# A change to a kernel

A Trainium2 kernel in Tile for eight cores. Each change is traced through the code before it is run; then its result is given, and at the end why.

## The inputs

From the reference program:

~~~python
kernel_name = 'mk_conv_seq_d1_conv_nhwc512_91566b'
~~~

The reference program's inputs, by name, type and shape, before any split over the cores:

~~~text
x: bfloat16 [8, 30, 30, 512]
L0_conv_w_q: bfloat16 [512, 512]
L0_conv_b_q: bfloat16 [512]
L0_conv_w_k: bfloat16 [512, 512]
L0_conv_b_k: bfloat16 [512]
L0_conv_w_v: bfloat16 [512, 512]
L0_conv_b_v: bfloat16 [512]
L0_conv_w_o: bfloat16 [512, 512]
L0_conv_b_o: bfloat16 [512]
L0_conv_dist_bias: bfloat16 [60, 8]
L0_conv_dir_bias: bfloat16 [16, 8]
L0_conv_ln1_g: bfloat16 [512]
L0_conv_ln1_b: bfloat16 [512]
L0_conv_w1: bfloat16 [512, 2048]
L0_conv_b1: bfloat16 [2048]
L0_conv_w2: bfloat16 [2048, 512]
L0_conv_b2: bfloat16 [512]
L0_conv_ln2_g: bfloat16 [512]
L0_conv_ln2_b: bfloat16 [512]
~~~

## The kernel

This version passes the check below.

~~~python
import numpy as np
import ml_dtypes
import concourse.bass as bass
import concourse.tile as tile
from concourse import mybir
from concourse.replica_groups import get_cc_xor_peer_info
BF = mybir.dt.bfloat16
F32 = mybir.dt.float32
AF = mybir.ActivationFunctionType
ALU = mybir.AluOpType
AX = mybir.AxisListType
G = 30
S = G * G
D = 512
NH = 8
DK = 64
FF = 2048
EPS = 1e-5
KT = 120
NKT = 8
SP = KT * NKT
BL = 450
OFF = (0, 128, 256, 322)
PITCH = 60
TR = 62
TN = TR * PITCH
ML = 43 * PITCH
QT = 90
MLQ = 30 * PITCH
BIAS_MAX = 8.0
INV_MIN, INV_MAX = 4e-31, 1.1e26
MW = 2592
GOOD = 2 * 128 * 64 + 2 * 76 * NH
def input_shard_spec():
    return {"x": (("core_a", "core_b", "hbm"), None, None, None)}
def _one_hot_bias_table(sign):
    a = np.arange(TR)[:, None]
    b = np.arange(PITCH)[None, :]
    dh = sign * (a - 29) + 0 * b
    dw = sign * (b - 29) + 0 * a
    dist = np.sqrt(dh.astype(np.float64) ** 2 + dw.astype(np.float64) ** 2)
    di = np.minimum(dist.astype(np.int64), 59)
    ang = np.arctan2(dh.astype(np.float64), dw.astype(np.float64)) + np.pi
    ri = (ang / (2.0 * np.pi) * 16.0).astype(np.int64) % 16
    ri = np.where((dh == 0) & (dw == 0), 0, ri)
    ok = (np.abs(dh) < G) & (np.abs(dw) < G)
    oh = np.zeros((76, TR, PITCH), np.float32)
    for i in range(TR):
        for j in range(PITCH):
            if ok[i, j]:
                oh[di[i, j], i, j] = 1.0
                oh[60 + ri[i, j], i, j] = 1.0
    return oh.reshape(76, TN).astype(ml_dtypes.bfloat16)
def kernel(tc, ins, outs):
    nc = tc.nc
    with (
        tc.sbuf_pool(name="const", bufs=1) as cp,
        tc.sbuf_pool(name="big", bufs=1) as bp,
        tc.sbuf_pool(name="lap", bufs=1) as lp,
        tc.sbuf_pool(name="lap2", bufs=1) as l2,
        tc.sbuf_pool(name="work", bufs=2) as wp,
        tc.sbuf_pool(name="small", bufs=4) as sp,
        tc.psum_pool(name="psS", bufs=3) as psS,
        tc.psum_pool(name="psM", bufs=1) as psM,
        tc.manual_schedule(engines={mybir.EngineType.PE, mybir.EngineType.SP}),
    ):
        _body(tc, nc, ins, outs, cp, bp, lp, l2, wp, sp, psS, psM)
def _body(tc, nc, ins, outs, cp, bp, lp, l2, wp, sp, psS, psM):
    x = ins["x"].rearrange("b h w d -> (b h w) d")
    out = outs[0].rearrange("b h w d -> b (h w) d")
    W = {k[len("L0_conv_"):]: v for k, v in ins.items() if k != "x"}
    onehot_d = nc.inline_tensor(_one_hot_bias_table(1), "bias_onehot")
    onehot_q_d = nc.inline_tensor(_one_hot_bias_table(-1), "bias_onehot_by_query")
    ident_d = nc.inline_tensor(np.eye(128, dtype=np.float32).astype(ml_dtypes.bfloat16), "ident128")
    tab_d = nc.dram_tensor("bias_exp_table", [NH, TN], BF)
    tabq_d = nc.dram_tensor("bias_table_by_query", [NH, TN], F32)
    ctx_d = nc.dram_tensor("ctx_rows", [S, D], BF)
    ident = cp.tile([128, 128], BF, name="ident")
    nc.scalar.dma_start(ident[:], ident_d[:])
    xs = lp.tile([KT, NKT, D], BF, name="xs", offset=0)
    for t in (0, 2, 4):
        nc.sync.dma_start(xs[:, t:t + 2, :], x[t * KT:(t + 2) * KT, :].rearrange("(t p) d -> p t d", p=KT))
    warm = cp.tile([128, 512], BF, name="warm")
    nc.vector.memset(warm[:], 0.0)
    def weight(pool, name, n, **kw):
        w = pool.tile([128, W[name].shape[0] // 128, n], BF, name="t_" + name, **kw)
        return w, W[name][:, :].rearrange("(k p) n -> p k n", p=128)
    wq, wq_d = weight(lp, "w_q", D, offset=24576)
    wk, wk_d = weight(lp, "w_k", D, offset=28672)
    wv, wv_d = weight(lp, "w_v", D, offset=32768)
    wo, wo_d = weight(bp, "w_o", D)
    w1, w1_d = weight(bp, "w1", FF)
    oh = lp.tile([76, TN], BF, name="oh", offset=8192)
    nc.scalar.dma_start(wq[:, :, 0:128], wq_d[:, :, 0:128])
    nc.gpsimd.dma_start(wk[:, :, 0:128], wk_d[:, :, 0:128])
    nc.sync.dma_start(oh[:], onehot_d[:])
    nc.sync.dma_start(xs[:, 6, :], x[6 * KT:7 * KT, :])
    nc.sync.dma_start(xs[0:60, 7, :], x[7 * KT:S, :])
    nc.sync.dma_start(wv[:], wv_d)
    tabs = cp.tile([76, NH], BF, name="tabs")
    def colvec(v):
        return v[:].rearrange("(n p) -> p n", p=128)
    casts = []
    def vec128(name, n, eng):
        raw = cp.tile([128, n], BF, name=name + "_r")
        eng.dma_start(raw[:], colvec(W[name]))
        v = cp.tile([128, n], F32, name=name + "_c")
        casts.append(lambda: nc.gpsimd.tensor_copy(v[:], raw[:]))
        return v
    def row128(name, eng):
        v = cp.tile([128, D], BF, name=name + "_b")
        h = W[name][:]
        eng.dma_start(v[:], bass.AP(h.tensor, h.offset, [[0, 128], [1, D]]))
        return v
    bqk = cp.tile([128, 2, 4], BF, name="bqk")
    nc.gpsimd.dma_start(bqk[:, 0, :], colvec(W["b_q"]))
    nc.gpsimd.dma_start(bqk[:, 1, :], colvec(W["b_k"]))
    nc.scalar.dma_start(tabs[0:60, :], W["dist_bias"][:, :])
    nc.scalar.dma_start(tabs[60:76, :], W["dir_bias"][:, :])
    bv = row128("b_v", nc.sync)
    nc.sync.dma_start(wq[:, :, 128:D], wq_d[:, :, 128:D])
    nc.sync.dma_start(wk[:, :, 128:D], wk_d[:, :, 128:D])
    bqs = cp.tile([128, 4], F32, name="bqs")
    bk = cp.tile([128, 4], F32, name="bk")
    KK = l2.tile([128, 4, SP], BF, name="KK", offset=0)
    Q = l2.tile([128, 4, S], BF, name="Q", offset=7680)
    VA = l2.tile([KT, NKT, NH, DK + 1], BF, name="VA", offset=14880)
    nc.vector.memset(KK[:, :, S:SP], 0.0)
    nc.gpsimd.memset(VA[:, 7, :, :], 0.0)
    nc.gpsimd.memset(VA[:, 0:7, :, DK:DK + 1], 1.0)
    nc.gpsimd.memset(VA[0:60, 7, :, DK:DK + 1], 1.0)
    eps = cp.tile([128, 1], F32, name="eps")
    nc.gpsimd.memset(eps[:], EPS)
    powm = cp.tile([128, 1], F32, name="powm")
    nc.gpsimd.memset(powm[:], -0.5)
    ones = cp.tile([KT, KT], F32, name="ones")
    nc.vector.memset(ones[:], -1.0 / KT)
    xT = lp.tile([128, 4, S], BF, name="xT", offset=36864)
    def keep_warm(n):
        ps = psS.tile([128, 2, 512], F32, name="ps_w", tag="s")
        for _ in range(n):
            nc.tensor.matmul(ps[:, 0, :], warm[:, 0:128], warm[:], start=True, stop=True)
    start = tc.manual_schedule(engines={mybir.EngineType.Activation, mybir.EngineType.DVE, mybir.EngineType.Pool})
    start.__enter__()
    keep_warm(5)
    def x_transposed(t):
        n = KT if t < 7 else 60
        if t % 4 < 2 or t > 3:
            ps = psM.tile([128, 4, 128], BF, name="ps_t", tag="mm" if t % 2 == 0 else "c")
        else:
            ps = psS.tile([128, 4, 128], BF, name="ps_t2", tag="s")
        for k in range(4):
            nc.tensor.transpose(ps[:, k, 0:n], xs[0:n, t, k * 128:(k + 1) * 128], ident[0:n, 0:n])
        dst, src = xT[:, :, t * KT:t * KT + n], ps[:, :, 0:n]
        nc.vector.tensor_copy(dst, src)
    nshift = cp.tile([KT, 4], F32, name="nshift")
    def proj_q(p, b):
        c = slice(b * BL, (b + 1) * BL)
        ps = psM.tile([128, 512], F32, name="ps_q", tag="mm")
        for k in range(4):
            nc.tensor.matmul(ps[:, 0:BL], wq[:, k, p * 128:(p + 1) * 128], xT[:, k, c], start=(k == 0), stop=(k == 3))
        with tc.high_priority():
            nc.vector.tensor_scalar(Q[:, p, c], ps[:, 0:BL], 0.125, bqs[:, p:p + 1], ALU.mult, ALU.add)
    def proj_k(p, b):
        c = slice(b * BL, (b + 1) * BL)
        if p == 0 and b == 0:
            ps = psS.tile([128, 512], F32, name="ps_k0", tag="s")
        else:
            ps = psM.tile([128, 512], F32, name="ps_k", tag="mm")
        for k in range(4):
            nc.tensor.matmul(ps[:, 0:BL], wk[:, k, p * 128:(p + 1) * 128], xT[:, k, c], start=(k == 0), stop=(k == 3))
        with tc.high_priority():
            nc.vector.tensor_scalar_add(KK[:, p, c], ps[:, 0:BL], bk[:, p:p + 1])
    top = {}
    def shift_max(p):
        top[p] = sp.tile([KT, 1], F32, name="cs", tag="cs")
        ps = psS.tile([128, 2, 512], F32, name="ps_e", tag="s")
        for e in range(2):
            r = slice(64 * e, 64 * e + 64)
            nc.tensor.matmul(ps[0:KT, e, 0:128], KK[r, p, KT:2 * KT], Q[r, p, 0:128], start=True, stop=True)
        with tc.high_priority():
            nc.vector.tensor_reduce(top[p][:], ps[0:KT, :, 0:128], AX.XY, ALU.max)
    def shift_mean(p):
        if p == 0:
            ps = psS.tile([128, 512], F32, name="ps_c0", tag="s")
        else:
            ps = psM.tile([128, 512], F32, name="ps_c", tag="c")
        nc.tensor.matmul(ps[0:KT, 0:1], ones[:], top[p][:], start=True, stop=True)
        with tc.high_priority():
            nc.vector.tensor_copy(nshift[:, p:p + 1], ps[0:KT, 0:1])
    def v_tiles(t, p, m=2):
        c = slice(p * 128, (p + 1) * 128)
        ps = psM.tile([128, 4, 128], F32, name="ps_v", tag="mm")
        for s in range(m):
            n = KT if t + s < 7 else 60
            for k in range(4):
                nc.tensor.matmul(ps[0:n, s, :], xT[:, k, (t + s) * KT:(t + s) * KT + n], wv[:, k, c],
                                 start=(k == 0), stop=(k == 3))
        b = bv[:, c]
        for n, w in ((KT, slice(0, m)),) if t + m < 8 else ((KT, slice(0, m - 1)), (60, slice(m - 1, m))):
            nt = w.stop - w.start
            nc.vector.tensor_tensor(VA[0:n, t + w.start:t + w.stop, 2 * p:2 * p + 2, 0:DK],
                                    ps[0:n, w, :].rearrange("p t (h d) -> p t h d", h=2),
                                    bass.AP(b.tensor, b.offset, [[b.ap[0][0], n], [0, nt], [DK, 2], [1, DK]]), ALU.add)
    te = lp.tile([NH, TN], BF, name="te", offset=16384)
    def bias_table(c):
        ps = psS.tile([128, 2, 512], F32, name="ps_b", tag="s")
        for s in range(2):
            o = (2 * c + s) * 465
            nc.tensor.matmul(ps[0:NH, s, 0:465], tabs[:], oh[:, o:o + 465], start=True, stop=True)
        nc.scalar.activation(te[:, 2 * c * 465:(2 * c + 2) * 465].rearrange("h (s n) -> h s n", s=2),
                             ps[0:NH, :, 0:465], AF.Exp)
    for t in range(4):
        x_transposed(t)
    nc.vector.tensor_scalar_mul(bqs[:], bqk[:, 0, :], 0.125)
    nc.vector.tensor_copy(bk[:], bqk[:, 1, :])
    proj_q(0, 0)
    proj_k(0, 0)
    x_transposed(4)
    x_transposed(5)
    shift_max(0)
    bias_table(0)
    bias_table(1)
    x_transposed(6)
    shift_mean(0)
    x_transposed(7)
    bias_table(2)
    bias_table(3)
    good = cp.tile([128, 4], F32, name="good")
    nc.gpsimd.memset(good[:], 0.0)
    junk = cp.tile([128, 64], BF, name="junk")
    def count_good(c, v, lim, op):
        np_, nf = v.shape
        nc.vector.tensor_scalar(junk[0:np_, 0:nf], v, lim, None, op, ALU.add, accum_out=good[0:np_, c:c + 1])
    count_good(0, tabs[:], -BIAS_MAX, ALU.is_ge)
    count_good(1, tabs[:], BIAS_MAX, ALU.is_le)
    nc.sync.dma_start(tab_d[:], te[:])
    th = tab_d[:]
    def bias_tile(p, b):
        m = l2.tile([KT, 2, MW], BF, name="M", tag="M", offset=23200, bufs=2)
        first = 15 * PITCH * (1 - b)
        for e in range(2):
            nc.sync.dma_start(m[:, e, 0:ML], bass.AP(th.tensor, th.offset + (2 * p + e) * TN + first,
                                                     [[PITCH, 4], [1, G], [1, ML]]))
        return m
    RL = cp.tile([128, 16, 4], F32, name="RL")
    last = {}
    def scores(n, t):
        p, b = units[n]
        ps = psS.tile([128, 2, 512], F32, name="ps_s", tag="s")
        for e in range(2):
            r = slice(64 * e, 64 * e + 64)
            nc.tensor.matmul(ps[0:KT, e, 0:BL], KK[r, p, t * KT:(t + 1) * KT], Q[r, p, b * BL:(b + 1) * BL],
                             start=True, stop=True)
        last["ps"] = ps
        return ps
    def weigh(n, t, ps, P, m):
        p, b = units[n]
        pv = P[:, :, t, :]
        nc.scalar.activation(pv, ps[0:KT, :, 0:BL], AF.Exp, bias=nshift[:, p:p + 1])
        o0 = (4 * t + 14) * PITCH + 29
        mv = bass.AP(m.tensor, m.offset + o0, [list(m.ap[0]), [MW, 2], [-PITCH, 15], [-1, G]])
        p4 = pv.rearrange("p e (a c) -> p e a c", c=G)
        eng = nc.gpsimd if t in ((1, 3, 5) if 0 < n < 6 else (1, 5) if n < 7 else ()) else nc.vector
        mults.append((n, lambda: eng.tensor_tensor(p4, p4, mv, ALU.mult)))
    mults = []
    def flush(keep=0):
        while len(mults) > keep:
            mults.pop(0)[1]()
    def group(n, g, P, m):
        pss = [scores(n, t) for t in (2 * g, 2 * g + 1)]
        for t, ps in zip((2 * g, 2 * g + 1), pss):
            weigh(n, t, ps, P, m)
    ctx = bp.tile([128, 8, D], BF, name="ctx")
    pend = []
    def drain(n_, pool=psM, tag="c"):
        for _ in range(n_):
            if not pend:
                return
            C, b, h, P, i = pend.pop(0)
            if C[0] is None:
                C[0] = pool.tile([128, 4, DK + 1], F32, name="C", tag=tag)
            o = OFF[i]
            c = C[0]
            for t in range(NKT):
                nc.tensor.matmul(c[:, i, :], P[:, h % 2, t, o:o + 128], VA[:, t, h, :], start=(t == 0), stop=(t == NKT - 1))
            if i == 3:
                r = RL[:, b * 8 + h, :]
                rb = bass.AP(r.tensor, r.offset, [list(r.ap[0]), list(r.ap[1]), [0, DK]])
                with tc.high_priority():
                    nc.vector.reciprocal(r, c[:, :, DK])
                    nc.vector.tensor_tensor(ctx[:, 4 * b:4 * b + 4, h * DK:(h + 1) * DK], c[:, :, 0:DK], rb, ALU.mult)
    def layer_norm_stats(y, act=False):
        st = sp.tile([128, 6], F32, name="st", tag="st")
        nc.vector.bn_stats(st[:], y)
        mv = sp.tile([128, 2], F32, name="mv", tag="mv")
        nc.vector.bn_aggr(mv[:], st[:])
        rs = sp.tile([128, 1], F32, name="rs", tag="rs")
        if act:
            nc.scalar.activation(rs[:], mv[:, 1:2], AF.Sqrt, bias=eps[:])
            nc.vector.reciprocal(rs[:], rs[:])
        else:
            nc.gpsimd.tensor_scalar_add(rs[:], mv[:, 1:2], EPS)
            nc.gpsimd.tensor_tensor(rs[:], rs[:], powm[:], ALU.pow)
        return mv, rs
    z1 = l2.tile([128, 8, D], BF, name="z1", offset=72736)
    res = l2.tile([128, 8, D], BF, name="res", offset=80928)
    aT = bp.tile([128, 4, S], BF, name="aT")
    xr = bp.tile([128, 8, D], BF, name="xr")
    cTs = [wp.tile([128, 4, 128], BF, name="cT%d" % i, bufs=1) for i in range(4)]
    def oproj_t(j, eng):
        ps = psM.tile([128, 2, 4, 128], BF, name="ps_ct", tag="mm" if j % 4 == 0 and j == 0 or j == 6 else "c")
        for e in range(2):
            for k in range(4):
                nc.tensor.transpose(ps[:, e, k, :], ctx[:, j + e, k * 128:(k + 1) * 128], ident[:])
        if eng is not None:
            for e in range(2):
                oproj_c(j, e, ps, eng)
        return ps
    def oproj_c(j, e, ps, eng):
        if eng is nc.vector:
            with tc.high_priority():
                nc.vector.tensor_copy(cTs[(j + e) % 4][:], ps[:, e, :, :])
        else:
            nc.scalar.activation(cTs[(j + e) % 4][:], ps[:, e, :, :], AF.Copy)
    def oproj_m(j, pool, tag, add=False):
        oproj_ln(j, oproj_mm(j, pool, tag, add))
    def oproj_mm(j, pool, tag, add=False):
        y = pool.tile([128, 512], F32, name="ps_o", tag=tag)
        if not add:
            nc.tensor.matmul(y[:], ident[:], xr[:, j, :], start=True, stop=False)
        for k in range(4):
            nc.tensor.matmul(y[:], cTs[j % 4][:, k, :], wo[:, k, :], start=(add and k == 0), stop=(k == 3))
        if add:
            ys = wp.tile([128, D], F32, name="y", tag="y")
            nc.vector.tensor_tensor(ys[:], y[:], xr[:, j, :], ALU.add)
            return ys
        return y
    def oproj_ln(j, y):
        with tc.high_priority():
            mv, rs = layer_norm_stats(y[:])
            nm = sp.tile([128, 1], F32, name="nmr", tag="nmr")
            nc.gpsimd.tensor_scalar(nm[:], mv[:, 0:1], rs[:], -1.0, ALU.mult, ALU.mult)
            nc.scalar.activation(z1[:, j, :], y[:], AF.Identity, bias=nm[:], scale=rs[:])
    def residual(b):
        for j in range(4 * b, 4 * b + 4):
            nc.vector.tensor_tensor(res[:, j, :], z1[:, j, :], vecs["g1r"][:], ALU.mult)
            nc.vector.tensor_tensor(res[:, j, :], res[:, j, :], vecs["b12"][:], ALU.add)
    def to_features(b, ks=range(4)):
        for k in ks:
            ps = psS.tile([128, 512], BF, name="ps_at", tag="s")
            for i, o in enumerate(OFF):
                nc.tensor.transpose(ps[:, o:o + 128], z1[:, 4 * b + i, k * 128:(k + 1) * 128], ident[:])
            if b == 0 and k % 2 == 0:
                nc.scalar.activation(aT[:, k, b * BL:(b + 1) * BL], ps[:, 0:BL], AF.Identity,
                                     bias=vecs["b1l"][:, k:k + 1], scale=vecs["g1"][:, k:k + 1])
            else:
                with tc.high_priority():
                    nc.vector.tensor_scalar(aT[:, k, b * BL:(b + 1) * BL], ps[:, 0:BL], vecs["g1"][:, k:k + 1],
                                            vecs["b1l"][:, k:k + 1], ALU.mult, ALU.add)
    def ffn1_mm(b, f, ps=None):
        if ps is None:
            ps = psS.tile([128, 2, 512], F32, name="ps_h", tag="s")
        for e in range(2):
            for k in range(4):
                nc.tensor.matmul(ps[:, e, 0:BL], w1[:, k, (f + e) * 128:(f + e + 1) * 128], aT[:, k, b * BL:(b + 1) * BL],
                                 start=(k == 0), stop=(k == 3))
        return ps
    def ffn1_act(hT, f, ps):
        for e in range(2):
            nc.scalar.activation(hT[:, f + e, :], ps[:, e, 0:BL], AF.Gelu, bias=vecs["bf1"][:, f + e:f + e + 1])
    def ffn1(b, hT, f):
        ffn1_act(hT, f, ffn1_mm(b, f))
    def ffn2(hT, j):
        o = OFF[j % 4]
        if j == 7:
            return ffn2_last(hT, j)
        ps = psM.tile([128, 512], F32, name="ps_f", tag="mm" if j % 2 else "c")
        for f in range(16):
            nc.tensor.matmul(ps[:], hT[:, f, o:o + 128], w2[:, f, :], start=(f == 0), stop=(f == 15))
        y = wp.tile([128, D], F32, name="y2", tag="y")
        nc.vector.tensor_tensor(y[:], ps[:], res[:, j, :], ALU.add)
        mv, rs = layer_norm_stats(y[:], act=j >= 4)
        nc.vector.scalar_tensor_tensor(y[:], y[:], mv[:, 0:1], vecs["g2r"][:], ALU.subtract, ALU.mult)
        fin = z1[:, j, :]
        nc.vector.scalar_tensor_tensor(fin, y[:], rs[:], vecs["b2l"][:], ALU.mult, ALU.add)
        return fin
    def ffn2_last(hT, j):
        o = OFF[j % 4]
        y = wp.tile([128, D], F32, name="y2", tag="y")
        st = sp.tile([128, 2, 6], F32, name="st2", tag="st2")
        for e in range(2):
            c = slice(256 * e, 256 * e + 256)
            ps = psS.tile([128, 256], F32, name="ps_l", tag="s")
            for f in range(16):
                nc.tensor.matmul(ps[:], hT[:, f, o:o + 128], w2[:, f, c], start=(f == 0), stop=(f == 15))
            nc.vector.tensor_tensor(y[:, c], ps[:], res[:, j, c], ALU.add)
            nc.vector.bn_stats(st[:, e, :], y[:, c])
        mv = sp.tile([128, 2], F32, name="mv", tag="mv")
        nc.vector.bn_aggr(mv[:], st[:])
        rs = sp.tile([128, 1], F32, name="rs", tag="rs")
        nc.scalar.activation(rs[:], mv[:, 1:2], AF.Sqrt, bias=eps[:])
        nc.vector.reciprocal(rs[:], rs[:])
        nc.vector.scalar_tensor_tensor(y[:], y[:], mv[:, 0:1], vecs["g2r"][:], ALU.subtract, ALU.mult)
        fin = z1[:, j, :]
        nc.vector.scalar_tensor_tensor(fin, y[:], rs[:], vecs["b2l"][:], ALU.mult, ALU.add)
        return fin
    vecs = {}
    def load_vecs():
        for k_, n in (("bo", "b_o"), ("g1r", "ln1_g"), ("b1r", "ln1_b"), ("b2", "b2"), ("g2r", "ln2_g"), ("b2l", "ln2_b")):
            vecs[k_] = row128(n, nc.sync)
        vecs["g1"] = vec128("ln1_g", 4, nc.sync)
        vecs["b1l"] = vec128("ln1_b", 4, nc.sync)
        vecs["bf1"] = vec128("b1", 16, nc.sync)
        vecs["b12"] = cp.tile([128, D], BF, name="b12")
        casts.append(lambda: nc.gpsimd.tensor_tensor(vecs["b12"][:], vecs["b1r"][:], vecs["b2"][:], ALU.add))
    def load_xr(b):
        nc.sync.dma_start(xr[:, 4 * b:4 * b + 3, :], x[b * BL:b * BL + 384, :].rearrange("(t p) d -> p t d", p=128))
        nc.sync.dma_start(xr[:, 4 * b + 3, :], x[b * BL + OFF[3]:b * BL + OFF[3] + 128, :])
    def add_bo(j):
        nc.gpsimd.tensor_tensor(xr[:, j, :], xr[:, j, :], vecs["bo"][:], ALU.add)
    LAG = {0: 9, 1: 9, 2: 9, 3: 9, 4: 6, 5: 4, 6: 5, 7: 3, 8: 3, 9: 4, 10: 4, 11: 3, 12: 2, 13: 1}
    units = [(p, b) for p in range(4) for b in range(2)]
    fill = {}
    def at(n, f, *a):
        fill.setdefault(n, []).append((f, a))
    for n, f, *a in (
            (0, proj_k, 0, 1), (1, v_tiles, 0, 0, 4), (2, proj_q, 0, 1), (3, v_tiles, 4, 0, 4),
            (4, proj_q, 1, 0), (5, proj_k, 1, 0), (6, shift_max, 1), (6, v_tiles, 0, 1, 4), (7, shift_mean, 1), (7, proj_k, 1, 1),
            (9, v_tiles, 4, 1), (10, proj_q, 1, 1), (11, v_tiles, 6, 1), (12, proj_q, 2, 0), (13, proj_k, 2, 0),
            (14, shift_max, 2), (14, v_tiles, 0, 2), (15, shift_mean, 2), (15, proj_k, 2, 1),
            (17, v_tiles, 2, 2), (18, proj_q, 2, 1), (19, v_tiles, 4, 2), (20, proj_q, 3, 0), (21, proj_k, 3, 0),
            (22, shift_max, 3), (22, v_tiles, 6, 2), (23, shift_mean, 3), (23, proj_k, 3, 1),
            (25, v_tiles, 0, 3), (26, proj_q, 3, 1), (27, v_tiles, 2, 3), (28, v_tiles, 4, 3), (29, v_tiles, 6, 3)):
        at((n, 1), f, *a)
    AV = {8: (4, 0), 9: (3, 0), 10: (1, 0), 11: (3, 0), 12: (1, 0), 13: (1, 0), 14: (3, 0),
          16: (4, 0), 17: (3, 0), 18: (1, 0), 19: (3, 0), 20: (1, 0), 21: (1, 0), 22: (3, 0),
          24: (4, 0), 25: (3, 0), 26: (1, 0), 27: (3, 0), 28: (1, 2), 29: (2, 0), 30: (0, 4)}
    w2 = None
    Ms = {}
    for n in range(2):
        Ms[n] = bias_tile(*units[n])
    load_vecs()
    for n, (p, b) in enumerate(units):
        if n not in Ms:
            Ms[n] = bias_tile(p, b)
        if n == 2:
            load_xr(0)
            load_xr(1)
        if n in (3, 4):
            for k in (2 * n - 6, 2 * n - 5):
                nc.sync.dma_start(w1[:, k, :], w1_d[:, k, :])
        if n == 5:
            nc.sync.dma_start(wo[:], wo_d)
        if n == 7:
            w2, w2_d = weight(lp, "w2", D, offset=24576)
        P = l2.tile([KT, 2, NKT, BL], BF, name="P%d" % (n % 3), tag="P%d" % (n % 3), offset=43936 + 14400 * (n % 3), bufs=1)
        for g in range(4 if n < 7 else 3):
            group(n, g, P, Ms[n][:])
            before, behind = AV.get(4 * n + g, (0, 0))
            drain(before)
            for f, a in fill.pop((4 * n + g, 1), ()):
                f(*a)
            drain(behind)
            flush(LAG.get(4 * n + g, 0))
            if casts and 4 * n + g == 10:
                for f in casts:
                    f()
            for j in {15: (0,), 19: (1,), 23: (2,), 25: (3,), 27: (4,), 28: (5, 6), 29: (7,)}.get(4 * n + g, ()):
                add_bo(j)
            if n == 7 and g == 0:
                nc.sync.dma_start(w2[:], w2_d)
        for e in range(2):
            C = [None]
            pend.extend((C, b, 2 * p + e, P, i) for i in range(4))
    halves = cp.tile([128, 2], F32, name="halves")
    nc.gpsimd.memset(halves[:], 0.0)
    for e in range(2):
        nc.gpsimd.memset(halves[64 * e:64 * e + 64, e:e + 1], 1.0)
    one1 = cp.tile([128, 1], F32, name="one1")
    nc.gpsimd.memset(one1[:], 1.0)
    gl = sp.tile([1, 1], F32, name="gl")
    h0 = lp.tile([128, 16, BL], BF, name="hT0", offset=0)
    s6 = scores(7, 6)
    drain(4)
    s7 = scores(7, 7)
    t0 = oproj_t(0, None)
    t2 = oproj_t(2, None)
    for e in range(2):
        oproj_c(0, e, t0, nc.vector)
    weigh(7, 6, s6, P, Ms[7][:])
    flush()
    oproj_c(2, 0, t2, nc.vector)
    weigh(7, 7, s7, P, Ms[7][:])
    flush()
    oproj_c(2, 1, t2, nc.vector)
    nc.scalar.activation(gl[:], last["ps"][0:1, 0, 0:1], AF.Gelu)
    for j in range(3):
        oproj_m(j, psS, "s")
    drain(4)
    drain(4, psM, "mm")
    oproj_m(3, psS, "s")
    t4 = oproj_t(4, nc.vector)
    t6 = oproj_t(6, nc.scalar)
    m4 = oproj_mm(4, psM, "c")
    to_features(0)
    m5 = oproj_mm(5, psM, "mm")
    rl_all = RL[:].rearrange("p a b -> p (a b)")
    count_good(2, rl_all, INV_MIN, ALU.is_ge)
    count_good(3, rl_all, INV_MAX, ALU.is_le)
    def exact_attention():
        ohq = lp.tile([76, TN], BF, name="ohq", offset=14432)
        nc.sync.dma_start(ohq[:], onehot_q_d[:])
        tq = l2.tile([NH, TN], F32, name="tq", offset=43936)
        for c in range(4):
            ps = psS.tile([128, 2, 512], F32, name="ps_bq", tag="s")
            for s in range(2):
                o = (2 * c + s) * 465
                nc.tensor.matmul(ps[0:NH, s, 0:465], tabs[:], ohq[:, o:o + 465], start=True, stop=True)
            nc.vector.tensor_copy(tq[:, 2 * c * 465:(2 * c + 2) * 465].rearrange("h (s n) -> h s n", s=2),
                                  ps[0:NH, :, 0:465])
        nc.sync.dma_start(tabq_d[:], tq[:])
        tqh = tabq_d[:]
        with tc.For_i(0, 4) as pair, tc.For_i(0, 2) as odd, tc.For_i(0, S // QT) as t:
            mq = l2.tile([QT, MLQ], F32, name="mq", offset=23200)
            sc = l2.tile([QT, S], F32, name="sc", offset=30400)
            pr = l2.tile([QT, S], BF, name="pr", offset=34016)
            pT = l2.tile([KT, NKT, QT], BF, name="pT", offset=35840)
            cf = l2.tile([QT, DK], BF, name="cf", offset=37280)
            kh = l2.tile([128, S], BF, name="kh", offset=37440)
            qh = l2.tile([128, QT], BF, name="qh", offset=39264)
            qm = l2.tile([128, QT], BF, name="qm", offset=39456)
            vh = l2.tile([KT, NKT, DK + 1], BF, name="vh", offset=39680)
            hm = l2.tile([128, 1], F32, name="hm", offset=40736)
            h = pair * 2 + odd
            nc.sync.dma_start(mq[:], bass.AP(tqh.tensor, tqh.offset + h * TN + t * (3 * PITCH),
                                             [[PITCH, 3], [1, G], [1, MLQ]]))
            nc.sync.dma_start(kh[:], KK[:, bass.ds(pair, 1), 0:S].rearrange("p o s -> p (o s)"))
            nc.sync.dma_start(qh[:], Q[:, bass.ds(pair, 1), bass.ds(t * QT, QT)].rearrange("p o s -> p (o s)"))
            nc.sync.dma_start(hm[:], halves[:, bass.ds(odd, 1)])
            nc.vector.tensor_scalar(qm[:], qh[:], hm[:], None, ALU.mult)
            nc.sync.dma_start(vh[:], VA[:, :, bass.ds(h, 1), :].rearrange("p t o d -> p t (o d)"))
            ps = psS.tile([128, 2, 512], F32, name="ps_x", tag="s")
            for s in range(2):
                nc.tensor.matmul(ps[0:QT, s, 0:BL], qm[:], kh[:, s * BL:(s + 1) * BL], start=True, stop=True)
            m = mq[:]
            for s in range(2):
                o0 = (29 - 15 * s) * PITCH + 29
                mv = bass.AP(m.tensor, m.offset + o0, [list(m.ap[0]), [-PITCH, 15], [-1, G]])
                nc.vector.tensor_tensor(sc[:, s * BL:(s + 1) * BL].rearrange("p (a c) -> p a c", c=G),
                                        ps[0:QT, s, 0:BL].rearrange("p (a c) -> p a c", c=G), mv, ALU.add)
            nm = sp.tile([QT, 1], F32, name="nm", tag="nm")
            nc.vector.tensor_reduce(nm[:], sc[:], AX.X, ALU.max, negate=True)
            nc.scalar.activation(pr[:], sc[:], AF.Exp, bias=nm[:])
            pt = psM.tile([128, NKT, 128], BF, name="ps_p", tag="mm")
            for c in range(NKT):
                w = KT if c < 7 else 60
                nc.tensor.transpose(pt[0:w, c, 0:QT], pr[:, c * KT:c * KT + w], ident[0:QT, 0:QT])
            nc.vector.tensor_copy(pT[:, 0:7, :], pt[0:KT, 0:7, 0:QT])
            nc.vector.tensor_copy(pT[0:60, 7, :], pt[0:60, 7, 0:QT])
            av = psM.tile([128, DK + 1], F32, name="ps_av", tag="c")
            for c in range(NKT):
                w = KT if c < 7 else 60
                nc.tensor.matmul(av[0:QT, :], pT[0:w, c, :], vh[0:w, c, :], start=(c == 0), stop=(c == NKT - 1))
            rl = sp.tile([QT, 1], F32, name="rlx", tag="rlx")
            nc.vector.reciprocal(rl[:], av[0:QT, DK:DK + 1])
            nc.vector.tensor_scalar(cf[:], av[0:QT, 0:DK], rl[:], None, ALU.mult)
            nc.sync.dma_start(ctx_d[bass.ds(t * QT, QT), bass.ds(h * DK, DK)], cf[:])
        for b in range(2):
            for i, o in enumerate(OFF):
                nc.sync.dma_start(ctx[:, 4 * b + i, :], ctx_d[b * BL + o:b * BL + o + 128, :])
    ps = psS.tile([128, 512], F32, name="ps_g", tag="s")
    nc.tensor.matmul(ps[0:1, 0:4], one1[:], good[:], start=True, stop=True)
    cnt = cp.tile([1, 1], F32, name="cnt")
    nc.vector.tensor_reduce(cnt[:], ps[0:1, 0:4], AX.X, ALU.add)
    cnti = cp.tile([1, 1], mybir.dt.int32, name="cnti")
    nc.vector.tensor_copy(cnti[:], cnt[:])
    oproj_ln(4, m4)
    oproj_ln(5, m5)
    start.__exit__(None, None, None)
    ffn1(0, h0, 0)
    ph = ffn1_mm(0, 2)
    ET = mybir.EngineType
    safe = nc.values_load(cnti[0:1, 0:1], engines=[ET.PE, ET.Activation, ET.DVE, ET.SP, ET.Pool])
    with tc.If(safe < GOOD, preferred_fallthrough_block=True):
        exact_attention()
        for j in range(0, 4, 2):
            oproj_t(j, nc.vector)
            oproj_m(j, psS, "s")
            oproj_m(j + 1, psS, "s")
        oproj_t(4, nc.vector)
        oproj_t(6, nc.vector)
        oproj_m(4, psM, "c")
        oproj_m(5, psM, "mm")
        to_features(0)
        ffn1(0, h0, 0)
        ffn1_mm(0, 2, ph)
    ffn1_act(h0, 2, ph)
    land = l2.tile([128, 8, 7, D], BF, name="land", offset=0)
    h1 = l2.tile([128, 16, BL], BF, name="hT1", offset=57344)
    with tc.collective(replica_groups=[list(range(8))], shared_outs=[land[:]], sems=8) as cc:
        def send(j, fin):
            lo = 62 if j % 4 == 3 else 0
            r0 = (j // 4) * BL + OFF[j % 4]
            total = sum(bin(get_cc_xor_peer_info(r, r).peer_dma_mask).count("1") for r in range(1, 8))
            for arm in tc.SwitchCoreId([ET.Pool, ET.SP], n=128):
                rank = arm.logical % 8
                if rank:
                    to = get_cc_xor_peer_info(arm.logical, rank, node_id_4=arm.node_id_4)
                    cc.remote_dma(land[lo:128, j, rank - 1, :], fin[lo:128, :], remote_sem=cc.sems[j], pid=to.peer_pid,
                                  routing_id=to.peer_routing_id, dma_engine_mask=to.peer_dma_mask)
                else:
                    cc.wait_entry_barrier(synchronizes=[land[:, j, :, :]])
                    cc.wait_inc(cc.sems[j], total, acquire=[land[:, j, :, :]])
                    nc.sync.dma_start(out[1:8, r0 + lo:r0 + 128, :].rearrange("r p d -> p r d"), land[lo:128, j, :, :])
        def own_rows(j):
            lo = 62 if j % 4 == 3 else 0
            r0 = (j // 4) * BL + OFF[j % 4]
            nc.scalar.dma_start(out[0, r0 + lo:r0 + 128, :], z1[lo:128, j, :])
        oproj_m(6, psM, "c", True)
        ffn1(0, h0, 4)
        oproj_m(7, psM, "mm", True)
        ffn1(0, h0, 6)
        for f in range(8, 16, 2):
            ffn1(0, h0, f)
        residual(0)
        for i in range(4):
            send(i, ffn2(h0, i))
            if i == 0:
                residual(1)
            if i < 2:
                to_features(1, (2 * i, 2 * i + 1))
        for f in range(0, 16, 2):
            ffn1(1, h1, f)
        for i in range(4):
            fin = ffn2(h1, i + 4)
            own_rows(i)
            send(4 + i, fin)
        for i in range(4):
            own_rows(4 + i)
~~~

## The check

Each version is built for the chip and then run in the instruction-level simulator with its race detector on. The run must end, and the outputs must be finite and agree with the reference within bounds. A version can fail by a data race, a semaphore race, a deadlock, NaN or inf, wrong values, a read of memory that it has not written, or a refusal by the build. The simulator fills memory that was never written with NaN and refuses most reads of bytes that still belong to an earlier tile. Tile gives a tile its slot at its first write; tiles of one tag take their slots in the order in which the code first writes them, while other ready work may be reordered; a deadlock over slots is found when the kernel is built.

## Change 1, to the kernel above

~~~diff
--- before.py
+++ after.py
@@ -143,6 +143,8 @@
     start = tc.manual_schedule(engines={mybir.EngineType.Activation, mybir.EngineType.DVE, mybir.EngineType.Pool})
     start.__enter__()
     keep_warm(5)
+    gl = sp.tile([1, 1], F32, name="gl")
+    nc.scalar.activation(gl[:], warm[0:1, 0:1], AF.Exp)
     def x_transposed(t):
         n = KT if t < 7 else 60
         if t % 4 < 2 or t > 3:
@@ -308,8 +310,8 @@
     aT = bp.tile([128, 4, S], BF, name="aT")
     xr = bp.tile([128, 8, D], BF, name="xr")
     cTs = [wp.tile([128, 4, 128], BF, name="cT%d" % i, bufs=1) for i in range(4)]
-    def oproj_t(j, eng):
-        ps = psM.tile([128, 2, 4, 128], BF, name="ps_ct", tag="mm" if j % 4 == 0 and j == 0 or j == 6 else "c")
+    def oproj_t(j, eng, pool=psM, tag="c"):
+        ps = pool.tile([128, 2, 4, 128], BF, name="ps_ct", tag=tag)
         for e in range(2):
             for k in range(4):
                 nc.tensor.transpose(ps[:, e, k, :], ctx[:, j + e, k * 128:(k + 1) * 128], ident[:])
@@ -325,8 +327,8 @@
             nc.scalar.activation(cTs[(j + e) % 4][:], ps[:, e, :, :], AF.Copy)
     def oproj_m(j, pool, tag, add=False):
         oproj_ln(j, oproj_mm(j, pool, tag, add))
-    def oproj_mm(j, pool, tag, add=False):
-        y = pool.tile([128, 512], F32, name="ps_o", tag=tag)
+    def oproj_mm(j, pool, tag, add=False, out=None):
+        y = pool.tile([128, 512], F32, name="ps_o", tag=tag) if out is None else out
         if not add:
             nc.tensor.matmul(y[:], ident[:], xr[:, j, :], start=True, stop=False)
         for k in range(4):
@@ -337,11 +339,14 @@
             return ys
         return y
     def oproj_ln(j, y):
-        with tc.high_priority():
-            mv, rs = layer_norm_stats(y[:])
-            nm = sp.tile([128, 1], F32, name="nmr", tag="nmr")
-            nc.gpsimd.tensor_scalar(nm[:], mv[:, 0:1], rs[:], -1.0, ALU.mult, ALU.mult)
-            nc.scalar.activation(z1[:, j, :], y[:], AF.Identity, bias=nm[:], scale=rs[:])
+        oproj_apply(j, y, *oproj_stats(y))
+    def oproj_stats(y):
+        mv, rs = layer_norm_stats(y[:])
+        nm = sp.tile([128, 1], F32, name="nmr", tag="nmr")
+        nc.gpsimd.tensor_scalar(nm[:], mv[:, 0:1], rs[:], -1.0, ALU.mult, ALU.mult)
+        return nm, rs
+    def oproj_apply(j, y, nm, rs):
+        nc.scalar.activation(z1[:, j, :], y[:], AF.Identity, bias=nm[:], scale=rs[:])
     def residual(b):
         for j in range(4 * b, 4 * b + 4):
             nc.vector.tensor_tensor(res[:, j, :], z1[:, j, :], vecs["g1r"][:], ALU.mult)
@@ -431,11 +436,11 @@
             (14, shift_max, 2), (14, v_tiles, 0, 2), (15, shift_mean, 2), (15, proj_k, 2, 1),
             (17, v_tiles, 2, 2), (18, proj_q, 2, 1), (19, v_tiles, 4, 2), (20, proj_q, 3, 0), (21, proj_k, 3, 0),
             (22, shift_max, 3), (22, v_tiles, 6, 2), (23, shift_mean, 3), (23, proj_k, 3, 1),
-            (25, v_tiles, 0, 3), (26, proj_q, 3, 1), (27, v_tiles, 2, 3), (28, v_tiles, 4, 3), (29, v_tiles, 6, 3)):
+            (25, v_tiles, 0, 3), (26, proj_q, 3, 1), (27, v_tiles, 2, 3), (28, v_tiles, 4, 3, 4)):
         at((n, 1), f, *a)
     AV = {8: (4, 0), 9: (3, 0), 10: (1, 0), 11: (3, 0), 12: (1, 0), 13: (1, 0), 14: (3, 0),
           16: (4, 0), 17: (3, 0), 18: (1, 0), 19: (3, 0), 20: (1, 0), 21: (1, 0), 22: (3, 0),
-          24: (4, 0), 25: (3, 0), 26: (1, 0), 27: (3, 0), 28: (1, 2), 29: (2, 0), 30: (0, 4)}
+          24: (4, 0), 25: (3, 0), 26: (1, 0), 27: (3, 0), 28: (1, 0), 29: (4, 0), 30: (4, 0)}
     w2 = None
     Ms = {}
     for n in range(2):
@@ -479,13 +484,12 @@
         nc.gpsimd.memset(halves[64 * e:64 * e + 64, e:e + 1], 1.0)
     one1 = cp.tile([128, 1], F32, name="one1")
     nc.gpsimd.memset(one1[:], 1.0)
-    gl = sp.tile([1, 1], F32, name="gl")
     h0 = lp.tile([128, 16, BL], BF, name="hT0", offset=0)
     s6 = scores(7, 6)
-    drain(4)
+    drain(4, psM, "mm")
     s7 = scores(7, 7)
     t0 = oproj_t(0, None)
-    t2 = oproj_t(2, None)
+    t2 = oproj_t(2, None, psM, "mm")
     for e in range(2):
         oproj_c(0, e, t0, nc.vector)
     weigh(7, 6, s6, P, Ms[7][:])
@@ -499,9 +503,15 @@
         oproj_m(j, psS, "s")
     drain(4)
     drain(4, psM, "mm")
-    oproj_m(3, psS, "s")
-    t4 = oproj_t(4, nc.vector)
-    t6 = oproj_t(6, nc.scalar)
+    m3 = oproj_mm(3, psS, "s")
+    t4 = oproj_t(4, None, psS, "s")
+    t6 = oproj_t(6, None, psS, "s")
+    a3 = oproj_stats(m3)
+    for e in range(2):
+        oproj_c(4, e, t4, nc.vector)
+    for e in range(2):
+        oproj_c(6, e, t6, nc.scalar)
+    oproj_apply(3, m3, *a3)
     m4 = oproj_mm(4, psM, "c")
     to_features(0)
     m5 = oproj_mm(5, psM, "mm")
@@ -575,11 +585,9 @@
     nc.vector.tensor_reduce(cnt[:], ps[0:1, 0:4], AX.X, ALU.add)
     cnti = cp.tile([1, 1], mybir.dt.int32, name="cnti")
     nc.vector.tensor_copy(cnti[:], cnt[:])
-    oproj_ln(4, m4)
-    oproj_ln(5, m5)
     start.__exit__(None, None, None)
-    ffn1(0, h0, 0)
-    ph = ffn1_mm(0, 2)
+    ph0 = ffn1_mm(0, 0)
+    ph2 = ffn1_mm(0, 2)
     ET = mybir.EngineType
     safe = nc.values_load(cnti[0:1, 0:1], engines=[ET.PE, ET.Activation, ET.DVE, ET.SP, ET.Pool])
     with tc.If(safe < GOOD, preferred_fallthrough_block=True):
@@ -590,12 +598,16 @@
             oproj_m(j + 1, psS, "s")
         oproj_t(4, nc.vector)
         oproj_t(6, nc.vector)
-        oproj_m(4, psM, "c")
-        oproj_m(5, psM, "mm")
         to_features(0)
-        ffn1(0, h0, 0)
-        ffn1_mm(0, 2, ph)
-    ffn1_act(h0, 2, ph)
+        oproj_mm(4, psM, "c", out=m4)
+        oproj_mm(5, psM, "mm", out=m5)
+        ffn1_mm(0, 0, ph0)
+        ffn1_mm(0, 2, ph2)
+        nc.scalar.activation(gl[:], eps[0:1, :], AF.Gelu)
+    ffn1_act(h0, 0, ph0)
+    ffn1_act(h0, 2, ph2)
+    oproj_ln(4, m4)
+    oproj_ln(5, m5)
     land = l2.tile([128, 8, 7, D], BF, name="land", offset=0)
     h1 = l2.tile([128, 16, BL], BF, name="hT1", offset=57344)
     with tc.collective(replica_groups=[list(range(8))], shared_outs=[land[:]], sems=8) as cc:
~~~

### Trace

1. The hunks in order.
- An early `gl` tile (pool `sp`) is written by an Exp of `warm[0:1, 0:1]`.
- `oproj_t` takes pool and tag, default `psM`/`"c"`.
- `oproj_mm` gains `out=`, which skips the tile call.
- `oproj_ln` is split into `oproj_stats` and `oproj_apply`, without `high_priority`.
- `v_tiles` for p=3 becomes one call at 28 with m=4, and the call at 29 goes. AV entries 28, 29 and 30 change.
- The later `gl` tile call is removed.
- The first tail drain and t2 move to `"mm"`.
- t4 and t6 move to `psS` `"s"`, and j=3 is split.
- `oproj_ln(4, m4)` and `oproj_ln(5, m5)` move from before the If to after it.
- `ph0` and `ph2` are both computed before the If and activated after it.
- The If rewrites m4, m5, `ph0` and `ph2` in place and reloads Gelu through `gl`.

2. `nc.scalar.activation(gl[:], warm[0:1, 0:1], AF.Exp)`: `warm` is written by `nc.vector.memset(warm[:], 0.0)`, earlier in the code. The operands are a [1,1] bf16 input and an fp32 SBUF output, and exp(0)=1. `gl` keeps its name for the later Gelu writes. `eps[0:1, :]` is [1,1] and is written by the gpsimd memset. Nothing wrong here.

3. v_tiles(4, 3, 4): t=4 and m=4, so s=0..3 covers tiles 4 to 7, with n=60 for tile 7. The output is [128,4,128] fp32, which is 2048 bytes, one bank. The four groups run one after another, so a later first matmul clearing the bank's bits does not hurt a finished group. `t + m < 8` is false, so the add splits into slice(0,3) with 120 rows and slice(3,4) with 60 rows. All written rows are covered.

4. Does any drain read VA for p=3 too early? The sum of AV before slot 28 is 11+5+11+5+11 = 43. Slot 28 takes item 43 (i=3 of a group of unit 5). Slot 29 takes 44 to 47 (unit 5, p=2), and slot 30 takes 48 to 51 (unit 6, p=3). The p=3 tiles end at slot 28, so the data come first. The total is 52, the same as the old 43+3+2+4. The tail drains take 52–55, 56–59 and 60–63, each starting at i=0, so each C is a fresh group.

5. Tail PSUM order. `drain(4, psM, "mm")` puts C in `"mm"`; its reciprocal and multiply on VectorE are emitted right there. t0 takes `"c"`, whose last holder was the C of slot 30, also consumed by then. t2 takes `"mm"` after that C is read. Both transposes read `ctx` rows 0 to 3, which need the same multiply, so no reversed wait appears. `drain(4)` then takes `"c"` after t0's two copies, and the next drain takes `"mm"` after t2's copies; all of those copies are emitted earlier.

6. `"s"` has three slots. y0, y1 and y2 are released by their applies, emitted inside `oproj_m`. m3 takes y0's slot, t4 takes y1's and t6 takes y2's. On VectorE come stats of m3, then the copies of t4; on ScalarE come the copies of t6, then apply 3. Copy of t6 overwrites `cTs[2]` and `cTs[3]`, whose readers (matmuls for j=2 and m3) stand earlier on TensorE. No engine waits here for something behind it. `to_features(0)` then rotates through the same three slots, each consumer emitted with its tile.

7. Pools across the If. `psM` is opened with `bufs=1`, so `"mm"` and `"c"` have one slot each. `psS` has `bufs=3`, and two of its slots are held by `ph0` and `ph2`, since `ffn1_act(h0, 0, ph0)` and `ffn1_act(h0, 2, ph2)` stand after the If. One `"s"` slot remains for `ps_g`'s successors: `ps_bq`, `ps_x`, `ps_o` and `ps_at`. Each such tile is consumed before the next one's write is needed, except as the queue order demands; `oproj_m(j)` and `oproj_m(j + 1)` can alternate on one slot. By itself this is slow but feasible.

8. What holds `"c"` and `"mm"` at the If? `m4 = oproj_mm(4, psM, "c")` first writes `"c"`, and `m5 = oproj_mm(5, psM, "mm")` first writes `"mm"`, both before the If. In the earlier version their last readers were `oproj_ln(4, m4)` and `oproj_ln(5, m5)` in front of `start.__exit__`, so both slots were free on entering the If. Now those lines stand after `ffn1_act(h0, 2, ph2)`, behind the If, and the If itself writes m4 and m5 by `out=m4` and `out=m5`. A tile's release depends on all its accessors, so neither slot is freed until after the If.

9. Does the If body want those slots? In `exact_attention`, `pt = psM.tile([128, NKT, 128], BF, name="ps_p", tag="mm")` is first written by `nc.tensor.transpose(pt[0:w, c, 0:QT], ...)`. That write needs `"mm"`, held by m5. m5's release waits for `oproj_mm(5, psM, "mm", out=m5)`, later on the same TensorE order inside the same If, and for `oproj_ln(5, m5)` after the If. The If is scheduled as one unit, and TensorE is under `manual_schedule`, so neither can move ahead of the transpose. The transpose waits for a release that waits for the transpose: a cycle.

10. The same happens for `"c"`: `av = psM.tile(..., tag="c")` waits for m4, as does `oproj_t(4, nc.vector)`, whose default is now `psM`, `"c"`. `oproj_t(0)` and `oproj_t(2)` in the If ask for `"c"` as well. The `out=` arguments spare the two `oproj_mm` calls an allocation, but cover none of these tiles.

11. Could the fallback branch being untaken at run time save it? `safe < GOOD` is a run-time value, but the body is traced and its slots are assigned when the kernel is built. The cycle is therefore met whatever the inputs are.

12. Remaining places, briefly. The in-If `to_features(0)` now precedes `oproj_mm(4, ...)`; `aT` columns 0 to 449 need only z1 rows 0 to 3, which the loop above wrote. In the If, `ffn1_mm(0, 0, ph0)` restarts its groups with `start=(k == 0)`. Values would be sound if the slots could be had.

13. Weighing: the arithmetic and the tail reordering hold. The fault is slot ownership: single-slot tags `"mm"` and `"c"` kept by m5 and m4 across an If whose body allocates from both. It does not depend on schedule or data, and it comes up at build time, before anything is simulated. The forecast is a deadlock over slots, first at `ps_p` in `exact_attention`.

Verdict before the run: it deadlocks (chance of passing: 4 in 100).

### Result

The version deadlocked.

~~~text
concourse.bass_interp.DeadlockException: Deadlock detected!
Tile ps_p_1768 (needed by I-1708, BassTileLoopBlock from kernel.py::534) is waiting for a slot of tag 'mm' of pool 'psM' (bufs=1); all of that tag's slots are held by ps_o_1647.
If the tiles on a line above must be live at the same time, raise bufs= for their tag or give some of them another tag.
Core 0, ins I-1792, InstDMACopy from kernel.py::581 deadlocked waiting for instruction I-1791, InstDMACopy from kernel.py::578 to complete in instruction I-1792
Core 0, ins I-1792, InstDMACopy from kernel.py::581 deadlocked waiting for instruction I-1708, BassTileLoopBlock from kernel.py::534 to start in instruction I-1792
Core 0, ins I-1793, InstDMACopy from kernel.py::581 deadlocked waiting for instruction I-1791, InstDMACopy from kernel.py::578 to complete in instruction I-1793
Core 0, ins I-1793, InstDMACopy from kernel.py::581 deadlocked waiting for instruction I-1792, InstDMACopy from kernel.py::581 to start in instruction I-1793
Core 0, ins I-1794, InstDMACopy from kernel.py::581 deadlocked waiting for instruction I-1793, InstDMACopy from kernel.py::581 to start in instruction I-1794
Core 0, ins I-1796, InstDMACopy from kernel.py::581 deadlocked waiting for instruction I-1795, InstDMACopy 
~~~

## Trying a fix

Step 9 found it: `ps_p_1768`, needed by loop block I-1708, waits for tag 'mm' of `psM` (bufs=1), held by `ps_o_1647`, which is m5. Step 10's 'c' tiles meet m4 likewise. The fallback's temporaries need the remaining "s" slot, so both accumulators can stay live across the If.

~~~diff
--- before.py
+++ after.py
@@ -563,5 +563,5 @@
             nc.vector.tensor_reduce(nm[:], sc[:], AX.X, ALU.max, negate=True)
             nc.scalar.activation(pr[:], sc[:], AF.Exp, bias=nm[:])
-            pt = psM.tile([128, NKT, 128], BF, name="ps_p", tag="mm")
+            pt = psS.tile([128, NKT, 128], BF, name="ps_p", tag="s")
             for c in range(NKT):
                 w = KT if c < 7 else 60
@@ -569,5 +569,5 @@
             nc.vector.tensor_copy(pT[:, 0:7, :], pt[0:KT, 0:7, 0:QT])
             nc.vector.tensor_copy(pT[0:60, 7, :], pt[0:60, 7, 0:QT])
-            av = psM.tile([128, DK + 1], F32, name="ps_av", tag="c")
+            av = psS.tile([128, DK + 1], F32, name="ps_av", tag="s")
             for c in range(NKT):
                 w = KT if c < 7 else 60
@@ -594,9 +594,9 @@
         exact_attention()
         for j in range(0, 4, 2):
-            oproj_t(j, nc.vector)
+            oproj_t(j, nc.vector, psS, "s")
             oproj_m(j, psS, "s")
             oproj_m(j + 1, psS, "s")
-        oproj_t(4, nc.vector)
-        oproj_t(6, nc.vector)
+        oproj_t(4, nc.vector, psS, "s")
+        oproj_t(6, nc.vector, psS, "s")
         to_features(0)
         oproj_mm(4, psM, "c", out=m4)
~~~

No tile in the If then asks for "mm" or "c". With `ph0` and `ph2` holding two of three "s" slots, `ps_x`, `ps_p` and `ps_av` take turns on the third, each read out before the next is written; the `ps_ct`, `ps_o` and `ps_at` tiles do the same. Both moved attention tiles fit a 4096-byte slot, so PSUM does not grow. The main risk is rotation on one slot inside the nested loops, or a fault hidden after the If. Chance of passing: 82 in 100.

The patched version deadlocked.

~~~text
concourse.bass_interp.DeadlockException: Deadlock detected!
Tile ps_x_1760 (needed by I-1708, BassTileLoopBlock from kernel.py::534) is waiting for a slot of tag 's' of pool 'psS' (bufs=3); only 2 of that tag's slots are held (by ps_h_1662, ps_h_1671), but this control-flow block can't start until as many are free as its body uses.
If the tiles on a line above must be live at the same time, raise bufs= for their tag or give some of them another tag.
Core 0, ins I-1792, InstDMACopy from kernel.py::581 deadlocked waiting for instruction I-1791, InstDMACopy from kernel.py::578 to complete in instruction I-1792
Core 0, ins I-1792, InstDMACopy from kernel.py::581 deadlocked waiting for instruction I-1708, BassTileLoopBlock from kernel.py::534 to start in instruction I-1792
[cut]
~~~

### A second try, on top of the first

The first cure fell short. It freed the loop of `psM`, but, as the message puts it, this control-flow block can't start until as many slots are free as its body uses. The body had `ps_x`, `ps_p` and `ps_av` on tag 's' (bufs=3), while `ps_h_1662` and `ps_h_1671`, the tiles `ph0` and `ph2`, hold two until `ffn1_act` after the If. Hence I-1708 never starts, and taking turns inside it does not help; the printed message is cut after that. The loop therefore has to ask for one 's' slot. The scores have the shape of `ph0`, and `av` fits in m4. Both tiles hold values that the If recomputes later, by `ffn1_mm(0, 0, ph0)` and `out=m4`, and nothing reads them before. Only `ps_p`, which is bf16, keeps a tile of its own.

~~~diff
--- before.py
+++ after.py
@@ -551,5 +551,5 @@
             nc.vector.tensor_scalar(qm[:], qh[:], hm[:], None, ALU.mult)
             nc.sync.dma_start(vh[:], VA[:, :, bass.ds(h, 1), :].rearrange("p t o d -> p t (o d)"))
-            ps = psS.tile([128, 2, 512], F32, name="ps_x", tag="s")
+            ps = ph0
             for s in range(2):
                 nc.tensor.matmul(ps[0:QT, s, 0:BL], qm[:], kh[:, s * BL:(s + 1) * BL], start=True, stop=True)
@@ -569,5 +569,5 @@
             nc.vector.tensor_copy(pT[:, 0:7, :], pt[0:KT, 0:7, 0:QT])
             nc.vector.tensor_copy(pT[0:60, 7, :], pt[0:60, 7, 0:QT])
-            av = psS.tile([128, DK + 1], F32, name="ps_av", tag="s")
+            av = m4[:, 0:DK + 1]
             for c in range(NKT):
                 w = KT if c < 7 else 60
~~~

The loop then allocates one 's' tile, and one slot is free beside `ph0` and `ph2`, so the count fits. Every matmul group placed in `ph0` or m4 begins with `start=True`, and each is rewritten in the If before its use after it. The new risk is that the loop writes tiles from outside, which must be ordered against the previous pass. The `ps_ct`, `ps_o` and `ps_at` tiles sit in the If but outside the loop; a like demand for slots there would show next. Chance of passing: 80 in 100.

The patched version passed the check.

The run confirms that the kernel builds and passes once the loop asks for a single `"s"` slot; it was not run on a chip. The first try's forecast, "take turns on the third", is false for the loop block. The patch cures the fault and keeps change 1. It gives up the fallback's own `"mm"` and `"c"` temporaries: `ps_p` and the `ps_ct` tiles now use the one free `"s"` slot, the scores are written into `ph0`, and `av` into m4. Whether the fallback branch was taken is not shown, so that this reuse of `ph0` and m4 keeps the values right rests on the reading of the code.

## Why change 1 failed

A tile keeps its slot until its last accessor, and an If or loop body needs its slots when the kernel is built. Before the change, both `oproj_ln` calls stood in front of the If, so `"mm"` and `"c"` were free inside it.

The first patch met a second rule, from its message, which speaks of a control-flow block and names a loop block: such a block starts only with as many slots free as its body uses, less those that its tiles already hold.

On a chip. The build stops while the instructions are being ordered, so no program exists and nothing reaches a chip.

The trace in hindsight. One line of step 1 is false, though nothing rests on it: `v_tiles` for p=3 keeps its calls at 25 and 27, and only the calls at 28 and 29 become one. Steps 8 and 9 decided it. The recount in step 4 holds: 43 drains before slot 28, then 1+4+4 to reach 52, and 12 more to 64.

Step 10's second cycle on `"c"` is in no message and was not run alone; the patched version lacks it, because no tile inside the If but m4 itself now uses `"c"`. Step 7's finding that one free `"s"` slot is feasible holds for the patched version, which still carries `ph0` and `ph2` across the If. It does not reach as far as a loop body with three `"s"` tiles, as the first try showed.

To carry over. When a tile's last reader moves past an If, or the If body rewrites that tile in place, list every tile of the same tag that the body uses: the slots that the body uses, less those that its tiles already hold, must be free before it starts. The body's slots are needed at build time even if the branch is never taken. For a loop block, count the slots that its whole body uses, less those that its tiles already hold, since the rest must be free before it starts.
